# A change to a kernel

A Trainium2 kernel in raw Bass. Each change is traced through the code before it is run; then its result is given, and at the end why.

## The inputs

From the reference program:

~~~python
kernel_name = 'mk_adaln_d1_jaxref_r8_7fcaa9'
~~~

The reference program's inputs, by name, type and shape:

~~~text
L0_attn_x: float32 [8, 256, 256]
L0_attn_W_qkv: float32 [8192, 256]
L0_attn_W_z: float32 [4096, 256]
L0_attn_W_b: float32 [32, 256]
L0_attn_W_a: float32 [32, 256]
L0_attn_conv_w: float32 [8192, 4]
L0_attn_dt_bias: float32 [32]
L0_attn_A_log: float32 [32]
L0_attn_norm_w: float32 [128]
L0_attn_W_out: float32 [256, 4096]
L0_ffn_w_gate: float32 [256, 1024]
L0_ffn_w_up: float32 [256, 1024]
L0_ffn_w_down: float32 [1024, 256]
L0_c: float32 [8, 256]
L0_wmod: float32 [256, 1536]
~~~

## The kernel

This version passes the check below. Parts that the changes do not touch are left out, as marked.

~~~python
from collections import namedtuple
from contextlib import ExitStack
import concourse.bass as bass
from concourse import mybir
ALU = mybir.AluOpType
ACT = mybir.ActivationFunctionType
AXX = mybir.AxisListType.X
F32 = mybir.dt.float32
F16 = mybir.dt.float16
P = 128
HP = P // 2
B, T, C = 8, 256, 256
NK, PV = 16, 2
# ... lines 14 to 18 left out
NB = B // BG
# ... lines 20 to 23 left out
NT = B * CH
STEPS = NK * NB
# ... lines 26 to 29 left out
UNITS = NT
# ... lines 31 to 34 left out
W_SCALE = 64.0
Y_SCALE = P ** 0.5 / (2.0 * W_SCALE * W_SCALE)
BETA, EG, NEGP, BSUF, KINDS = 0, 1, 2, 3, 4
# ... lines 38 to 40 left out
def adaln_deltanet_ffn(nc, x, wh, nw, wba, dtb, alog, wgate, wup, wdown, cT, wmod, out):
    with ExitStack() as ctx:
        def sb(name, shape, dt=F32):
            return ctx.enter_context(nc.sbuf_tensor(name, shape, dt))
        S = {}
        def sig(name):
            if name not in S:
                S[name] = ctx.enter_context(nc.semaphore(name))
            return S[name]
        def need(eng, name, count):
            if count <= 0:
                return
            eng.wait_ge(sig(name), count)
        bank = [ctx.enter_context(nc.psum_tensor(f"bank{i}", [P, 512], F32)) for i in range(8)]
        bP, bB, bS, bL = bank[0:2], bank[2:4], bank[4:6], bank[6:8]
# ... lines 56 to 90 left out
        e_b = sb("e_b", [P, U, P + 1])
# ... lines 92 to 119 left out
        ba_exp, ba_neg, ba_one, ba_dt = (sol[:, i].rearrange("p (t h) -> p t h", h=NV) for i in range(2, 6))
        glog = sol[:, 0].rearrange("p (t h) -> p t h", h=NV)
        setup_pt = pt[:].rearrange("p r u s -> p (r u s)")
        wmod_a = setup_pt[:, 0:6 * C]
        wmod_b = cc[:].rearrange("p i t -> p (i t)")[:, 0:6 * C]
        wmod_sb = (wmod_a, wmod_b)
        small = kx[:].rearrange("p r g i s -> p (r g i s)")
        wba_sb = small[:, 0:CK * 2 * NV].rearrange("p (k h) -> p k h", k=CK)
        rows = small[0:1, 128:128 + 2 * NV]
        dtb_b = small[:, 192:192 + NV]
        expA = small[:, 224:224 + NV]
        cT_sb = small[:, 256:256 + CK * B].rearrange("p (k b) -> p k b", k=CK)
        c_th = small[:, 272:272 + CK * B].rearrange("p (k b) -> p k b", k=CK)
        silu_c = small[:, 288:288 + CK * B].rearrange("p (k b) -> p k b", k=CK)
        stats = small[:, 304:304 + 6 * NT].rearrange("p (t s) -> p t s", s=6)
        mv = small[:, 400:400 + 2 * NT].rearrange("p (t s) -> p t s", s=2)
        ve = small[:, 432:432 + NT]
        rstd = small[:, 448:448 + NT]
        mod_rows = v[0:B].rearrange("p r t v d -> p (r t v d)")[:, 0:6 * C]
        gate_raw = mod_rows.rearrange("p (h i c) -> p h i c", h=2, i=3)[:, :, 2, :]
        gate_rows, g_sign = (kn[0:B, i].rearrange("p t s -> p (t s)").rearrange("p (h c) -> p h c", h=2) for i in range(2))
        g_abs = sol[0:B, 5].rearrange("p (h c) -> p h c", h=2)
        blockrows = yl[:, :, 0, :]
        same = hm
        gate_store = nc.dram_tensor("gate_store", (B, 2 * C), F32, kind="Internal").ap()
        wg_raw = w_raw[:, 0:WCOLS]
        cc_flat = cc[:].rearrange("p i t -> p (i t)")
        wu_raw = cc_flat
        wd_sb = ae[:].rearrange("p i u s -> p (i u s)").rearrange("p (f c) -> p f c", c=C)
        wg_parts = [w16[:, 0, a].rearrange("p (k n) -> p k n", k=CK) for a in range(2)]
        wu_flat = [g_le[:].rearrange("p r u s -> p (r u s)"), yl[:, 0:2].rearrange("p l u s -> p (l u s)")]
        wu_parts = [w_.rearrange("p (k n) -> p k n", k=CK) for w_ in wu_flat]
        gates_a = pt[:].rearrange("p r u s -> p (r u s)").rearrange("p (g c) -> p g c", c=C)
        gates_f = sol[:, 0:4].rearrange("p i n -> p (i n)").rearrange("p (g c) -> p g c", c=C)
# ... lines 154 to 160 stand in the diff
        f_adj, f_part, f_keep = (yl[:, i].rearrange("p u s -> p (u s)").rearrange("p (i n) -> p i n", i=PLANES)
                                 for i in (2, 3, 4))
        f_two = flat(yl[:, 5])[:, 0:512].rearrange("p (i n) -> p i n", i=2)
        yo = [sol[:, 4][:, 0:C], sol[:, 4][:, C:2 * C]]
        f_stats = f_small[:, 0:6 * 8].rearrange("p (t s) -> p t s", s=6)
        f_mv = f_small[:, 48:64].rearrange("p (t s) -> p t s", s=2)
        f_ve = f_small[:, 64:72]
        f_rstd = f_small[:, 72:80]
        x_t = x.rearrange("(n t p) c -> n p t c", p=P, t=TL)
        out_t = out.rearrange("(n p) c -> n p c", p=P)
        def N(s):
            return s.hp * LOOP + s.i
        def head(s):
            return s.hp * 2 + s.i // NB
        def blk(s):
            return s.i % NB
        def par(s):
            return (s.i // NB) % 2
        def ring(s):
            return s.i % 2
        def head_cols(s):
            return slice(head(s) * PV, head(s) * PV + PV)
        def col(kind, s, t, p_):
            h = head(s) * PV + p_
            return cols[:, kind, blk(s) * TL + t, h:h + 1]
        def over_tiles(ap):
            return ap.unsqueeze(1).unsqueeze(1).broadcast_to([P, TL, PV, P])
        def by_tiles(ap):
            return ap.rearrange("p (t v) s -> p t v s", v=PV)
        def weights(s, part, lo, hi):
            return w16[:, par(s), part, lo:hi]
        def lags(i):
            return [Step(n // LOOP, n % LOOP) if 0 <= n < STEPS else None for n in range(i, i - MOST - 1, -1)]
        MOST = 3
        def all_steps(eng, body, last_bodies):
            for i in range(STEPS + 1):
                body(*lags(i))
            for i in range(STEPS + 1, STEPS + MOST):
# ... lines 199 to 217 left out
        def _(sp):
# ... lines 219 to 229 left out
            sp.wait_ge(sig("gate_rows"), 5)
            sp.dma_start(gate_store, gate_rows.rearrange("p h c -> p (h c)")).then_inc(sig("gate_dma"), 16)
# ... lines 232 to 246 left out
            sp.wait_ge(sig("vt_ps"), STEPS * 2)
            sp.wait_ge(sig("kq_ps"), STEPS)
            sp.wait_ge(sig("qh"), STEPS)
            sp.wait_ge(sig("ql"), STEPS)
            sp.dma_start(wu_raw, wup.rearrange("p k n -> p (k n)")).then_inc(sig("wu_dma"), 16)
            sp.wait_ge(sig("rr"), (STEPS - 1) * 4)
            sp.wait_ge(sig("u0_ps"), STEPS - 1)
            load_inputs(0)
            sp.wait_ge(sig("o1_ps"), STEPS - 1)
            load_gates(gates_a, 0, 0).then_inc(sig("f_ga"), 16)
            sp.wait_ge(sig("al"), STEPS)
            sp.wait_ge(sig("ah"), STEPS)
            sp.wait_ge(sig("eb"), STEPS)
            sp.dma_start(wd_sb, wdown).then_inc(sig("wd_dma"), 16)
            sp.wait_ge(sig("rr"), STEPS * 4)
            sp.wait_ge(sig("u0_ps"), STEPS)
            load_inputs(1)
            sp.wait_ge(sig("o1_ps"), STEPS)
# ... lines 265 to 276 left out
        def _(pool):
# ... lines 278 to 306 left out
            def layernorm_rstd(b):
                ts = slice(b * TL, b * TL + TL)
                pool.wait_ge(sig("ln_aggr"), (b + 1) * TL)
                gp.tensor_tensor(ve[:, ts], mv[:, ts, 1], eps[:, 0:TL], ALU.add).then_inc(sig("ln_eps"), 1)
# ... lines 311 to 324 left out
            def decay_operand(s):
# ... lines 326 to 329 left out
                ts = slice(blk(s) * TL, blk(s) * TL + TL)
# ... lines 331 to 346 left out
            def masked_beta(s):
                n = N(s)
                need(pool, "eb", n)
                if n == 0:
                    pool.wait_ge(sig("cols_ready"), COLS_READY)
                ts = slice(blk(s) * TL, blk(s) * TL + TL)
# ... lines 353 to 355 left out
            def decay_beta(s):
# ... lines 357 to 361 left out
                gp.tensor_tensor(e_b[:, :, 1:P + 1], e_raw, b_le[:], ALU.mult).then_inc(sig("eb"), 1)
# ... lines 363 to 375 left out
            def output_scale(s):
# ... lines 377 to 380 left out
                gp.tensor_tensor(osc[:, 0], oss[:], n2m[:, blk(s), 1].unsqueeze(2).broadcast_to([P, TL, PV]),
                                 ALU.add).then_inc(sig("osc"), 1)
# ... lines 383 to 400 left out
            def add_input(j):
                pool.wait_ge(sig("x2_mul"), j + 1)
                pool.wait_ge(sig(f"f_x_{j // TL % 2}"), (j // TL // 2 + 1) * 16)
                gp.tensor_tensor(y_acc[:, j], y_acc[:, j], x_f[j // TL % 2][:, j % TL], ALU.add).then_inc(sig("x2_ready"), 1)
            def hidden_rstd(j):
                pool.wait_ge(sig("ln_aggr"), NT + j + 1)
                need(pool, "xn", NT + j - 7 if j > 7 else 0)
                r_ = slice(j % 8, j % 8 + 1)
                gp.tensor_tensor(f_ve[:, r_], f_mv[:, j % 8, 1:2], eps[:, 0:1], ALU.add).then_inc(sig("ln_eps"), 1)
                pool.wait_ge(sig("ln_eps"), NB + j + 1)
                gp.tensor_tensor(f_rstd[:, r_], f_ve[:, r_], mhalf[:, 0:1], ALU.pow).then_inc(sig("ln_rstd"), 1)
            def hidden_low(j):
                b, ts = j // TL, slice(j % TL * P, j % TL * P + P)
                pool.wait_ge(sig("f_hi"), j + 1)
                gp.tensor_tensor(h16[:, 1, :, b, ts], h_f[:, j % 4], h16[:, 0, :, b, ts], ALU.subtract).then_inc(sig("f_lo"), 1)
            def add_residual(j):
                pool.wait_ge(sig("yo_mul"), j + 1)
                gp.tensor_tensor(yo[j % 2], yo[j % 2], y_acc[:, j], ALU.add).then_inc(sig("yo_ready"), 1)
# ... lines 419 to 455 left out
            for u in range(UNITS):
# ... lines 457 to 463 left out
            for j in range(UNITS - 3, UNITS):
                add_residual(j)
        @block.tensor
        def _(pe):
# ... lines 468 to 474 left out
            for n_ in range(3):
                for kk in range(CK):
                    ins = m(bank[3 + n_][0:B, :], silu_c[:, kk, :], wmod_sb[kk][:, n_ * 512:n_ * 512 + 512],
# ... lines 478 to 481 left out
            m(bank[2][:, 0:2 * NV], ones[0:1, :], rows).then_inc(sig("rows_ps"), 1)
            pe.wait_ge(sig("rows_upper"), NL)
            for i in range(NL):
                ins = m(bank[6 + i // 4][:, P * (i % 4):P * (i % 4) + P], blockrows[:, i, :], blockrows[:, i, :])
# ... lines 486 to 488 left out
            for k in range(CK):
                for i in range(6):
                    c_ = i * C + k * P
                    ins = tr(bank[2][:, (k * 6 + i) * B:(k * 6 + i + 1) * B], mod_rows[:, c_:c_ + P], ident[0:B, 0:B])
            ins.then_inc(sig("modT_ps"), 1)
            for b in range(NB):
                for k in range(CK):
# ... lines 496 to 499 left out
                    for t in range(TL):
                        ins = tr(bank[k][:, t * P:t * P + P], xn[b % 2][:, t, k * P:k * P + P], ident[:])
                    ins.then_inc(sig("xnT_ps"), 1)
                for bb in ([b - 1] if b > 0 else []) + ([b] if b == NB - 1 else []):
# ... lines 504 to 506 left out
                    for t in range(TL):
                        for k in range(CK):
                            n_ = bb * TL + t
                            ins = m(bank[4 + n_ // 8][:, (n_ % 8) * 2 * NV:(n_ % 8 + 1) * 2 * NV],
# ... lines 511 to 517 left out
            m(bank[3][:], le[:], gl)
            m(bank[6][:], lt[:], gl)
            m(bank[7][:], gt[:], gl).then_inc(sig("cum_ps"), 1)
# ... lines 521 to 536 left out
            def decay_product(h, s):
                need(pe, "g_le", N(s) * 2 + 2)
                us_ = slice(4 * h, 4 * h + 4)
# ... lines 540 to 712 left out
            def bank_turn_output(h, s0, s3):
                if s0:
                    need(pe, f"conv{2 + h}", N(s0) * 3 + 3)
                else:
                    need(pe, "zg", min((N(s3) + 1) * 2 + h + 1, STEPS * 2 - 1 + h))
# ... lines 718 to 829 left out
            def turn_hidden(j):
                pe.wait_ge(sig("xn"), NT + j + 1)
                bk = bank[7 - j // 2] if j < TL else bank[1]
                if j < TL:
                    pe.wait_ge(sig("x_ready"), STEPS * NL)
                    pe.wait_ge(sig("xt_ready"), STEPS * NL)
                    pe.wait_ge(sig("ym"), STEPS * NL)
                else:
                    pe.wait_ge(sig("ya"), STEPS * 2)
# ... lines 839 to 843 left out
            def expand(bk, parts, u):
                b, q, hh = u // TL, u // 2, u % 2
                ts = slice(q % BG * T, q % BG * T + T)
                for p_ in range(PLANES):
                    cols_ = slice(p_ * C + hh * P, p_ * C + hh * P + P)
# ... lines 849 to 853 left out
            def gate(u):
                pe.wait_ge(sig("f_lo"), (u // 2 + 1) * 2)
                pe.wait_ge(sig("w_lo"), NK * 4 + 4)
                if u == 0:
                    pe.wait_ge(sig("iv"), STEPS)
                    pe.wait_ge(sig("pt"), STEPS)
                    pe.wait_ge(sig("vv"), STEPS * 2)
                elif u == 1:
                    pe.wait_ge(sig("oo"), STEPS)
                    pe.wait_ge(sig("u1"), STEPS)
                need(pe, "f_silu", (u - 1) * 2)
                for ins in expand(bank[2 + u % 2 * 2:4 + u % 2 * 2], wg_parts, u):
                    ins.then_inc(sig("gate_ps"), 1)
            def up(u):
# ... lines 868 to 870 left out
                need(pe, "f_h", u * 2)
                for ins in expand(bank[6:8], wu_parts, u):
                    ins.then_inc(sig("up_ps"), 1)
            def down_part(j, hh, first, last):
                bk = bank[j % 2] if j >= NT - 4 else bank[0]
                u = j // 2 * 2 + hh
                need(pe, "f_s", u + 1)
                if first:
                    pe.wait_ge(sig("wd_dma"), 16)
                    pe.wait_ge(sig("ya"), STEPS * 2)
                    need(pe, "yo_mul", j - 1 if j > NT - 4 else j)
                s_ = f_s[u % 4].rearrange("p (i n) -> p i n", i=PLANES)
# ... lines 883 to 925 left out
            for u in range(UNITS):
                if 0 < u and u + 1 < UNITS:
# ... lines 928 to 937 left out
        def _(act):
            A = nc.scalar.activation
            act.wait_ge(sig("cond_dma"), 48)
            A(c_th, cT_sb, ACT.Tanh, scale=0.5).then_inc(sig("silu_c"), 1)
            for n_ in range(3):
                act.wait_ge(sig("mod_ps"), n_ + 1)
                A(mod_rows[:, n_ * 512:n_ * 512 + 512], bank[3 + n_][0:B, :], ACT.Copy).then_inc(sig("mod_copied"), 1)
            act.wait_ge(sig("rows_ps"), 1)
            A(expA, bank[2][:, NV:2 * NV], ACT.Exp).then_inc(sig("rows_ready"), 1)
            A(dtb_b, bank[2][:, 0:NV], ACT.Copy).then_inc(sig("rows_ready"), 1)
            act.wait_ge(sig("modT_ready"), 1)
            for b in range(NB):
                for k in range(CK):
                    act.wait_ge(sig("xnT_ps"), b * CK + k + 1)
                    for g in range(BG):
                        s_ = b * BG + g
                        A(hT[:, b, k, g * T:g * T + T], bank[k][:, g * T:g * T + T], ACT.Identity,
                          scale=modT[:, k * 6 + 1, s_:s_ + 1], bias=modT[:, k * 6, s_:s_ + 1]).then_inc(sig("hT"), 1)
                act.wait_ge(sig("hT"), (b + 1) * CK * BG)
                A(h16[:, 0, :, b, :], hT[:, b], ACT.Copy).then_inc(sig("h_high"), 1)
            act.wait_ge(sig("w_dma"), 16)
            for q in range(4):
                A(w16[:, 0, 0, q * 512:q * 512 + 512], w_raw[:, q * 512:q * 512 + 512], ACT.Copy,
                  scale=W_SCALE).then_inc(sig("w_hi"), 1)
            act.wait_ge(sig("ba_parts"), 2)
            A(ba_exp, ba_neg, ACT.Exp).then_inc(sig("ba_exp"), 1)
            A(ba_one, ba[:, :, 0:NV], ACT.Exp, scale=-1.0).then_inc(sig("ba_exp"), 1)
            act.wait_ge(sig("ba_exp"), 1)
            A(ba_neg, ba_exp, ACT.Ln, bias=1.0).then_inc(sig("ba_ln"), 1)
            act.wait_ge(sig("cum_ps"), 1)
            for i, bk in enumerate((bank[3], bank[6], bank[7])):
                ins = A(cols[:, EG + i], bk[:].rearrange("p (t h) -> p t h", h=NV), ACT.Exp)
            ins.then_inc(sig("cum_exp"), 1)
            def last_tap(i, s):
# ... lines 972 to 982 left out
                A(cc[:, i], bP[i % 2][:], ACT.Copy, scale=wc[:, par(s), i, 3:4]).then_inc(sig("tap"), 1)
            def split_weights(s):
# ... lines 985 to 994 left out
                A(w16[:, 1 - par(s), 0, q * 512:q * 512 + 512], w_raw[:, q * 512:q * 512 + 512], ACT.Copy,
                  scale=W_SCALE).then_inc(sig("w_hi"), 1)
            def squares(i, s):
# ... lines 998 to 1000 left out
                A(sq[:, i], grid(bB[i]), ACT.Square).then_inc(sig(f"sq{i}"), 1)
            def keys_normed(s):
# ... lines 1003 to 1008 left out
                for t in range(TL):
                    A(kn[:, ring(s), t], bB[0][:, t * P:t * P + P], ACT.Copy, scale=rn[:, t:t + 1]).then_inc(sig("kn"), 1)
            def keys_turned(s):
# ... lines 1012 to 1014 left out
                A(k16[:, 0], grid(bB[1]), ACT.Copy).then_inc(sig("kh"), 1)
            def queries_high(s):
# ... lines 1017 to 1020 left out
                A(q16[:, 0].rearrange("p t s -> p (t s)"), cc[:, 1], ACT.Copy).then_inc(sig("qh"), 1)
            def cross_kept(s):
# ... lines 1023 to 1026 left out
                A(kx[:, ring(s)].rearrange("p g i s -> p (g i) s"), grid(bB[1]), ACT.Copy).then_inc(sig("kx"), 1)
            def values_turned(p_, s):
# ... lines 1029 to 1032 left out
                A(v[:, ring(s), :, p_], grid(bB[p_]), ACT.Copy).then_inc(sig("vv"), 1)
            def decay_exp(h, s):
                n = N(s)
                need(act, "e_ps", n * 2 + h + 1)
                need(act, "eb", n)
                A(e_raw[:, 4 * h:4 * h + 4], grid(bP[h]), ACT.Exp).then_inc(sig("ex"), 1)
            def high_half(s):
# ... lines 1040 to 1042 left out
                A(a_hi[:], at, ACT.Copy).then_inc(sig("ah"), 1)
            def inverse_odds(s):
                n = N(s)
                need(act, "h_ps", (n - 1) * 2)
                A(odds(inv[:, ring(s)]), ident16[:].rearrange("p (b h) -> p b h", h=2)[:, :, 1].unsqueeze(1)
                  .broadcast_to([P, U, HP]), ACT.Copy).then_inc(sig("io"), 1)
            def inverse_left(l, s):
                need(act, "left_ps", N(s) * NL + l + 1)
                A(lefts(inv[:, ring(s)], l), halves(bL[0], l), ACT.Copy).then_inc(sig("x_ready"), 1)
            def inverse_right(l, s):
                need(act, "right_ps", N(s) * NL + l + 1)
                A(rights(invT[:, ring(s)], l), halves(bL[1], l), ACT.Copy).then_inc(sig("xt_ready"), 1)
            def refined(s):
                n = N(s)
                need(act, "u1_ps", n)
                for h in range(2):
                    need(act, "tm_ps", n * 2 + h + 1)
                    A(tt[:, 4 * h:4 * h + 4], grid(bS[h]), ACT.Copy).then_inc(sig("tt"), 1)
            def first_scaled(s):
# ... lines 1062 to 1067 left out
                for g in range(BG):
                    for p_ in range(PV):
                        c_ = (g * PV + p_) * P
                        A(us[:, c_:c_ + P], bS[0][:, c_:c_ + P], ACT.Copy,
                          scale=col(BSUF, s, 2 * g, p_)).then_inc(sig("us"), 1)
            def first_kept(s):
# ... lines 1074 to 1076 left out
                A(u0, bS[0][:], ACT.Copy).then_inc(sig("u0"), 1)
            def first_output(s):
# ... lines 1079 to 1081 left out
                A(o[:].rearrange("p (g c) v d -> p g c (v d)", c=CH)[:, :, 0, :],
                  bS[0][:].rearrange("p (g n) -> p g n", g=BG), ACT.Copy).then_inc(sig("o0"), 1)
            def query_part(s):
# ... lines 1085 to 1087 left out
                for g in range(BG):
                    for p_ in range(PV):
                        c_ = (g * PV + p_) * P
                        A(qs[:, c_:c_ + P], bS[0][:, c_:c_ + P], ACT.Copy,
                          scale=col(EG, s, 2 * g + 1, p_)).then_inc(sig("qs"), 1)
            def second_kept(s):
# ... lines 1094 to 1096 left out
                A(u1, bS[1][:], ACT.Copy).then_inc(sig("u1"), 1)
            def output_squares(s):
# ... lines 1099 to 1103 left out
                A(osq[:], o[:].rearrange("p t v d -> p (t v) d"), ACT.Square).then_inc(sig("osq"), 1)
            def z_tanh(h, s):
                n = N(s)
                need(act, "z_ps", n * 2 + h + 1)
                need(act, "zg", (n - 1) * 2 + h + 1)
                A(zth[:, 2 * h:2 * h + 2].rearrange("p t d -> p (t d)"), bP[h][:], ACT.Tanh,
                  scale=0.5 / W_SCALE).then_inc(sig("z_tanh"), 1)
            def output_high(h, s):
                n = N(s)
                need(act, "gt_ps", n * 2 + h + 1)
                need(act, "y_ps", (n - 1) * 2 + h + 1)
                A(goT16[:, 0, 4 * h:4 * h + 4], grid(bP[h]), ACT.Copy, scale=nw_sb[:, 0:1]).then_inc(sig("gh"), 1)
            def gate_weights_high():
                act.wait_ge(sig("w_dma"), (NK + 1) * 16)
                need(act, "y_ps", (STEPS - NB) * 2)
                need(act, "z_ps", (STEPS - NB) * 2)
                for q in range(4):
                    qs_ = slice(q * 512, q * 512 + 512)
                    A(w16[:, 0, 0, qs_], wg_raw[:, qs_], ACT.Copy, scale=W_SCALE).then_inc(sig("w_hi"), 1)
            def up_weights_high(lo, hi):
                act.wait_ge(sig("wu_dma"), 16)
                need(act, "e_ps", STEPS * 2)
                for q in range(lo, hi):
                    qs_ = slice(q * 512, q * 512 + 512)
                    A(wu_flat[0][:, qs_], wu_raw[:, qs_], ACT.Copy, scale=W_SCALE).then_inc(sig("w_hi"), 1)
            def hidden_turned(j):
                b, g, ts = j // TL, j // CH, slice(j % TL * P, j % TL * P + P)
                act.wait_ge(sig("f_xnT_ps"), j + 1 if j >= TL else (j // 2 + 1) * 2)
                need(act, "f_lo", j - 3)
                if j == 0:
                    act.wait_ge(sig("n2"), STEPS * 2)
                    act.wait_ge(sig("z_ps"), STEPS * 2)
                bk = bank[7 - j // 2] if j < TL else bank[1]
                for k in range(CK):
                    c_ = (j % 2) * C + k * P
                    A(h_f[:, j % 4, k], bk[:, c_:c_ + P], ACT.Identity, scale=modT[:, k * 6 + 4, g:g + 1],
# ... lines 1140 to 1153 stand in the diff
                A(f_rank_in, f_h[u % 2], ACT.Abs).then_inc(sig("f_abs"), 1)
            def body(s0, s1, s2, s3):
                if s0:
                    last_tap(0, s0)
                if s2:
                    inverse_left(4, s2)
                if s0:
                    split_weights(s0)
                    last_tap(1, s0)
                if s2:
                    inverse_right(4, s2)
                if s1:
                    cross_kept(s1)
                if s2:
                    inverse_left(5, s2)
                if s1:
                    values_turned(0, s1)
                    values_turned(1, s1)
                    inverse_odds(s1)
                    if not s0:
                        gate_weights_high()
                if s2:
                    inverse_right(5, s2)
                if s0:
                    last_tap(2, s0)
                if s2:
                    refined(s2)
                if s0:
                    last_tap(3, s0)
                if s2:
                    first_scaled(s2)
                if s0:
                    squares(0, s0)
                if s2:
                    first_kept(s2)
                if s0:
                    squares(1, s0)
                if s1:
                    inverse_left(0, s1)
                    inverse_right(0, s1)
                if s2:
                    first_output(s2)
                if s3:
                    output_high(0, s3)
                    output_high(1, s3)
                if s2:
                    query_part(s2)
                    second_kept(s2)
                if s1:
                    inverse_left(1, s1)
                if s0:
                    keys_normed(s0)
                    decay_exp(0, s0)
                    decay_exp(1, s0)
                    keys_turned(s0)
                if s2:
                    output_squares(s2)
                if s1:
                    inverse_right(1, s1)
                    inverse_left(2, s1)
                    inverse_right(2, s1)
                if s0:
                    queries_high(s0)
                if s1:
                    z_tanh(0, s1)
                    inverse_left(3, s1)
                if s0:
                    high_half(s0)
                if s1:
                    inverse_right(3, s1)
# ... lines 1224 to 1230 stand in the diff
                    inverse_left(5, s2)
                    inverse_right(5, s2)
                    up_weights_high(0, 2)
                    refined(s2)
                    up_weights_high(2, 4)
                    first_scaled(s2)
                    first_kept(s2)
                    first_output(s2)
                    hidden_turned(0)
                    hidden_turned(1)
                output_high(0, s3)
                output_high(1, s3)
                if s2:
                    query_part(s2)
                    second_kept(s2)
                    hidden_turned(2)
                    hidden_turned(3)
                    output_squares(s2)
            all_steps(act, body, last_bodies)
# ... lines 1250 to 1256 stand in the diff
                    magnitude(u + 1)
        @block.vector
        def _(dve):
            V = nc.vector
            def silu_condition():
                dve.wait_ge(sig("silu_c"), 1)
                V.tensor_scalar(c_th, c_th, 1.0, 0.5, ALU.add, ALU.mult).then_inc(sig("silu_c"), 1)
                dve.wait_ge(sig("silu_c"), 2)
                V.tensor_tensor(silu_c, c_th, cT_sb, ALU.mult).then_inc(sig("silu_c"), 1)
            def layernorm_stats(b):
                dve.wait_ge(sig(f"x_dma_{b}"), 16)
                for t in range(TL):
                    V.bn_stats(stats[:, b * TL + t, :], x_in[b][:, t, :]).then_inc(sig("ln_stats"), 1)
                dve.wait_ge(sig("ln_stats"), (b + 1) * TL)
                for t in range(TL):
                    V.bn_aggr(mv[:, b * TL + t, :], stats[:, b * TL + t, :]).then_inc(sig("ln_aggr"), 1)
            def layernorm(b):
                dve.wait_ge(sig("ln_rstd"), b + 1)
                need(dve, "xnT_ps", (b - 1) * CK)
                for t in range(TL):
                    n_ = b * TL + t
                    V.tensor_scalar(xn[b % 2][:, t, :], x_in[b][:, t, :], mv[:, n_, 0:1], rstd[:, n_:n_ + 1],
                                    ALU.subtract, ALU.mult).then_inc(sig("xn"), 1)
            def modulation():
                dve.wait_ge(sig("modT_ps"), 1)
                V.tensor_copy(modT[:], bank[2][:, 0:CK * 6 * B].rearrange("p (m b) -> p m b", b=B)).then_inc(sig("modT_copied"), 1)
                dve.wait_ge(sig("modT_copied"), 1)
                plus = modT[:].rearrange("p (k h i) b -> p (k h) i b", k=CK, h=2)[:, :, 1, :]
                V.tensor_scalar(plus, plus, 1.0, None, ALU.add).then_inc(sig("modT_ready"), 1)
            def level_masks():
                dve.wait_ge(sig("same_ps"), 1)
                dve.wait_ge(sig("same_ends"), 2)
                for i in range(NL):
                    V.tensor_copy(same[:, i + 1, :], bank[6 + i // 4][:, P * (i % 4):P * (i % 4) + P]).then_inc(sig("same_ready"), 1)
                dve.wait_ge(sig("same_ready"), NL)
                for i in range(7):
                    V.tensor_tensor(mask[:, i, :], same[:, i, :], same[:, i + 1, :], ALU.subtract).then_inc(sig("mask_steps"), 1)
            def level_masks_diagonal():
                dve.wait_ge(sig("mask_steps"), 15)
                for i in range(7):
                    V.tensor_tensor(mask[:, i, :], mask[:, i, :], ident16[:], ALU.add).then_inc(sig("mask_done"), 1)
                V.scalar_tensor_tensor(maskT1[:], ident16[:], 2.0, maskT1[:], ALU.mult, ALU.subtract).then_inc(sig("mask_done"), 1)
                for u in range(U):
                    V.tensor_copy(yl[:, :, u], ident16[:].unsqueeze(1).broadcast_to([P, NL, P])).then_inc(sig("yl_ready"), 1)
            def low_hidden(b):
                dve.wait_ge(sig("h_high"), b + 1)
                V.tensor_tensor(h16[:, 1, :, b, :], hT[:, b], h16[:, 0, :, b, :], ALU.subtract).then_inc(sig("h_split"), 1)
            def guard_gates():
                dve.wait_ge(sig("mod_copied"), 3)
                V.tensor_scalar(g_sign, gate_raw, 0.0, 2.0, ALU.is_ge, ALU.mult).then_inc(sig("gate_rows"), 1)
                V.scalar_tensor_tensor(g_abs, gate_raw, -1.0, gate_raw, ALU.mult, ALU.max).then_inc(sig("gate_rows"), 1)
                dve.wait_ge(sig("gate_rows"), 2)
                V.tensor_scalar(g_sign, g_sign, -1.0, None, ALU.add).then_inc(sig("gate_rows"), 1)
# ... lines 1310 to 1316 stand in the diff
                    V.tensor_copy(ba[:, 8 * i:8 * i + 8], bank[4 + i][:].rearrange("p (t h) -> p t h", h=2 * NV)).then_inc(sig("ba_copied"), 1)
                dve.wait_ge(sig("ba_copied"), 2)
                dve.wait_ge(sig("rows_ready"), 2)
                av = ba[:, :, NV:2 * NV]
                V.tensor_tensor(av, av, dtb_b.unsqueeze(1).broadcast_to([P, NT, NV]), ALU.add).then_inc(sig("ba_shift"), 1)
                dve.wait_ge(sig("ba_shift"), 1)
                V.scalar_tensor_tensor(ba_neg, av, -1.0, av, ALU.mult, ALU.min).then_inc(sig("ba_parts"), 1)
                V.tensor_scalar(ba_dt, av, 0.0, None, ALU.max).then_inc(sig("ba_parts"), 1)
                dve.wait_ge(sig("ba_exp"), 2)
                V.tensor_scalar(ba_one, ba_one, 1.0, None, ALU.add).then_inc(sig("ba_steps"), 1)
                dve.wait_ge(sig("ba_parts"), 2)
                dve.wait_ge(sig("ba_ln"), 1)
                V.tensor_tensor(ba_dt, ba_dt, ba_neg, ALU.add).then_inc(sig("ba_steps"), 1)
                dve.wait_ge(sig("ba_steps"), 2)
                V.scalar_tensor_tensor(glog, ba_dt, -1.0, expA.unsqueeze(1).broadcast_to([P, NT, NV]), ALU.mult,
                                       ALU.mult).then_inc(sig("g_log"), 1)
                V.reciprocal(cols[:, BETA], ba_one).then_inc(sig("beta"), 1)
                dve.wait_ge(sig("g_log"), 1)
                V.tensor_copy(g_cols[:, 0], glog).then_inc(sig("g_cols"), 1)
                dve.wait_ge(sig("g_cols"), 1)
                V.tensor_tensor(g_cols[:, 1], glog, g_cols[:, 0], ALU.subtract).then_inc(sig("g_cols"), 1)
                dve.wait_ge(sig("cum_exp"), 1)
                V.tensor_scalar(cols[:, NEGP], cols[:, NEGP], -1.0, None, ALU.mult).then_inc(sig("cols_ready"), 1)
                dve.wait_ge(sig("beta"), 1)
                V.scalar_tensor_tensor(cols[:, BSUF], cols[:, BSUF], KQ_SCALE ** -2, cols[:, BETA], ALU.mult,
                                       ALU.mult).then_inc(sig("cols_ready"), 1)
                dve.wait_ge(sig("cols_ready"), 2)
                V.tensor_scalar(cols[:, BETA], cols[:, BETA], KQ_SCALE ** -2, None, ALU.mult).then_inc(sig("cols_ready"), 1)
                dve.wait_ge(sig("cols_ready"), 3)
                dve.wait_ge(sig("g_cols"), 2)
            silu_condition()
            layernorm_stats(0)
            layernorm(0)
            modulation()
            layernorm_stats(1)
# ... lines 1352 to 1363 left out
            for q in range(4):
                V.scalar_tensor_tensor(w16[:, 0, 1, q * 512:q * 512 + 512], w_raw[:, q * 512:q * 512 + 512], W_SCALE,
                                       w16[:, 0, 0, q * 512:q * 512 + 512], ALU.mult,
                                       ALU.subtract).then_inc(sig("w_lo"), 1)
            def tap_weights(to):
                raw = w_raw[:, WCOLS:].rearrange("p (b j) -> p b j", j=TAPS)
                V.tensor_scalar(wc[:, to, 0], raw[:, 0], 1.0 / W_SCALE, None, ALU.mult)
                V.tensor_scalar(wc[:, to, 1], raw[:, 1], KQ_SCALE / W_SCALE, None, ALU.mult)
                V.tensor_scalar(wc[:, to, 2:4], raw[:, 2:4], 1.0 / W_SCALE, None, ALU.mult).then_inc(sig("wc"), 1)
# ... lines 1373 to 1376 left out
            def convolve(i, j, s):
# ... lines 1378 to 1384 left out
                V.scalar_tensor_tensor(dst, src, wc[:, par(s), i, 3 - j:4 - j], dst, ALU.mult,
                                       ALU.add).then_inc(sig(f"conv{i}"), 1)
            def squared_norms(i, s):
                n = N(s)
                need(dve, f"sq{i}", n + 1)
                V.tensor_reduce(n2[:, blk(s), i], sq[:, i], AXX, ALU.add).then_inc(sig("n2"), 1)
# ... lines 1391 to 1399 left out
            def split_weights(s):
# ... lines 1401 to 1404 left out
                qs_ = slice(q * 512, q * 512 + 512)
                V.scalar_tensor_tensor(w16[:, to, 1, qs_], w_raw[:, qs_], W_SCALE, w16[:, to, 0, qs_], ALU.mult,
# ... lines 1407 to 1413 left out
            def decayed_keys(s):
                n = N(s)
                need(dve, "kk_ps", n + 1)
                need(dve, "eb", n + 1)
# ... lines 1418 to 1422 left out
            def decayed_queries(s):
                n = N(s)
                need(dve, "kq_ps", n + 1)
                need(dve, "eb", n + 1)
# ... lines 1427 to 1430 left out
            def unit_system(s):
# ... lines 1432 to 1435 left out
                V.tensor_tensor(a1[:, ring(s)], at, ident16[:].unsqueeze(1).broadcast_to([P, U, P]),
                                ALU.add).then_inc(sig("a1"), 1)
# ... lines 1438 to 1460 left out
            def second_rest(s):
# ... lines 1462 to 1464 left out
                for g in range(BG):
                    for p_ in range(PV):
                        c_, t = (g * PV + p_) * P, 2 * g + 1
                        V.scalar_tensor_tensor(rr[:, c_:c_ + P], bS[1][:, c_:c_ + P],
                                               col(NEGP, s, t, p_), v[:, ring(s), t, p_],
                                               ALU.mult, ALU.add).then_inc(sig("rr"), 1)
            def second_output(s):
# ... lines 1472 to 1476 left out
                V.tensor_tensor(o[:].rearrange("p (g c) v d -> p g c (v d)", c=CH)[:, :, 1, :],
                                bS[0][:].rearrange("p (g n) -> p g n", g=BG), qs.rearrange("p (g n) -> p g n", g=BG),
                                ALU.add).then_inc(sig("oo"), 1)
            def output_sums(s):
# ... lines 1481 to 1483 left out
                V.tensor_reduce(oss[:].rearrange("p t v -> p (t v)"), osq[:], AXX, ALU.add).then_inc(sig("oss"), 1)
            def z_gate(h, s):
# ... lines 1486 to 1488 left out
                V.scalar_tensor_tensor(zg[:, 2 * h:2 * h + 2].rearrange("p t d -> p (t d)"),
                                       zth[:, 2 * h:2 * h + 2].rearrange("p t d -> p (t d)"), 1.0, bP[h][:],
                                       ALU.add, ALU.mult).then_inc(sig("zg"), 1)
# ... lines 1492 to 1496 left out
            def add_output(h, s):
                n = N(s)
                need(dve, "y_ps", n * 2 + h + 1)
                dst = y_acc[:, blk(s) * TL + 2 * h:blk(s) * TL + 2 * h + 2].rearrange("p t c -> p (t c)")
                if head(s) == 0:
                    V.tensor_copy(dst, bP[h][:]).then_inc(sig("ya"), 1)
                else:
                    need(dve, "ya", (n - NB) * 2 + h + 1)
                    V.tensor_tensor(dst, dst, bP[h][:], ALU.add).then_inc(sig("ya"), 1)
            def gate_weights_low(q):
                dve.wait_ge(sig("w_hi"), NK * 4 + q + 1)
                qs_ = slice(q * 512, q * 512 + 512)
                V.scalar_tensor_tensor(w16[:, 0, 1, qs_], wg_raw[:, qs_], W_SCALE, w16[:, 0, 0, qs_], ALU.mult,
                                       ALU.subtract).then_inc(sig("w_lo"), 1)
            def up_weights_low(q):
                dve.wait_ge(sig("w_hi"), NK * 4 + 4 + q + 1)
                need(dve, "left_ps", STEPS * NL)
                need(dve, "right_ps", STEPS * NL)
                qs_ = slice(q * 512, q * 512 + 512)
                V.scalar_tensor_tensor(wu_flat[1][:, qs_], wu_raw[:, qs_], W_SCALE, wu_flat[0][:, qs_], ALU.mult,
                                       ALU.subtract).then_inc(sig("w_lo"), 1)
            def gated(j):
                dve.wait_ge(sig("ya"), (STEPS - NB + j // TL + 1) * 2)
                dve.wait_ge(sig("f_ga"), (j // 8 + 1) * 16)
                V.scalar_tensor_tensor(y_acc[:, j], y_acc[:, j], Y_SCALE, gates_a[:, j // CH], ALU.mult,
                                       ALU.mult).then_inc(sig("x2_mul"), 1)
            def hidden_stats(j):
                dve.wait_ge(sig("x2_ready"), j + 1)
                need(dve, "ln_rstd", NB + j - 7 if j > 7 else 0)
                V.bn_stats(f_stats[:, j % 8], y_acc[:, j]).then_inc(sig("ln_stats"), 1)
                dve.wait_ge(sig("ln_stats"), NT + j + 1)
                V.bn_aggr(f_mv[:, j % 8], f_stats[:, j % 8]).then_inc(sig("ln_aggr"), 1)
            def hidden_normed(j):
                dve.wait_ge(sig("ln_rstd"), NB + j + 1)
                if j == 0:
                    dve.wait_ge(sig("w_lo"), NK * 4 + 4)
# ... lines 1533 to 1548 stand in the diff
                    hs = slice(hf * 512, hf * 512 + 512)
                    dve.wait_ge(sig("f_silu"), u * 2 + hf + 1)
                    dve.wait_ge(sig("up_ps"), u * 2 + hf + 1)
                    V.tensor_tensor(f_h[u % 2][:, hs], f_gate[:, hs], bank[6 + hf][:], ALU.mult).then_inc(sig("f_h"), 1)
            def compare(u):
                dve.wait_ge(sig("f_abs"), u + 1)
                need(dve, "f_keep", u)
                a4 = f_rank_in.rearrange("p (f n) -> p f n", f=PLANES)
                V.tensor_tensor(f_adj[:, 1:4], a4[:, 0:3], a4[:, 1:4], ALU.is_ge).then_inc(sig("f_adj"), 1)
                V.tensor_tensor(f_adj[:, 0], a4[:, 0], a4[:, 3], ALU.is_lt).then_inc(sig("f_adj"), 1)
                V.tensor_tensor(f_two, a4[:, 0:2], a4[:, 2:4], ALU.is_ge).then_inc(sig("f_adj"), 1)
            def count(u):
                dve.wait_ge(sig("f_adj"), u * 3 + 3)
                V.scalar_tensor_tensor(f_part[:, 0:2], f_adj[:, 1:3], -1.0, f_two, ALU.add,
                                       ALU.add).then_inc(sig("f_part"), 1)
                V.tensor_tensor(f_part[:, 2], f_adj[:, 3], f_two[:, 0], ALU.subtract).then_inc(sig("f_part"), 1)
                V.tensor_tensor(f_part[:, 3], f_adj[:, 0], f_two[:, 1], ALU.subtract).then_inc(sig("f_part"), 1)
                dve.wait_ge(sig("f_part"), u * 3 + 3)
                need(dve, "f_s", u)
                V.tensor_tensor(f_keep, f_part, f_adj, ALU.subtract).then_inc(sig("f_keep"), 1)
            def select(u):
                if u == 0:
                    dve.wait_ge(sig("zo"), STEPS)
                elif u == 1:
                    dve.wait_ge(sig("go"), STEPS)
                dve.wait_ge(sig("f_keep"), u + 1)
                need(dve, "down_ps", (u // 2 - 1) * 2)
                h4 = f_h[u % 2].rearrange("p (f n) -> p f n", f=PLANES)
                s4 = f_s[u % 4].rearrange("p (f n) -> p f n", f=PLANES)
                V.scalar_tensor_tensor(s4, f_keep, 0.0, h4, ALU.is_ge, ALU.mult).then_inc(sig("f_s"), 1)
            def gate_down(j):
                dve.wait_ge(sig("down_ps"), j + 1)
                dve.wait_ge(sig("f_gf"), 32)
                need(dve, f"out_dma_{j % 2}", j // 2 * 16)
                bk = bank[j % 2] if j >= NT - 4 else bank[0]
                V.tensor_tensor(yo[j % 2], bk[:, (j % 2) * C:(j % 2) * C + C], gates_f[:, j // CH],
                                ALU.mult).then_inc(sig("yo_mul"), 1)
            def body(s0, s1, s2, s3):
# ... lines 1587 to 1621 left out
                    level_rows(1, s1)
                if s3:
                    output_low(0, s3)
                    output_low(1, s3)
                if s2:
                    second_output(s2)
                if s0:
                    split_weights(s0)
                if s1:
                    if not s0:
                        gate_weights_low(2)
                        gate_weights_low(3)
                    level_rows(2, s1)
                if s0:
                    keys_low(s0)
                if s2:
                    output_sums(s2)
                if s3:
                    add_output(0, s3)
                    add_output(1, s3)
                if s1:
                    level_rows(3, s1)
                if s0:
                    decayed_keys(s0)
                if s1:
                    z_gate(0, s1)
                if s0:
                    unit_system(s0)
                if s1:
                    level_rows(4, s1)
                    z_gate(1, s1)
                    if not s0:
                        for j in range(TL):
                            gated(j)
                if s0:
# ... lines 1657 to 1663 stand in the diff
                    level_rows(5, s2)
                    correction(s2)
                    for j in range(TL):
                        hidden_stats(j)
                    for j in range(TL):
                        hidden_normed(j)
                    up_weights_low(0)
                    up_weights_low(1)
                    second_rest(s2)
                    up_weights_low(2)
                    up_weights_low(3)
                output_low(0, s3)
                output_low(1, s3)
                if s2:
                    second_output(s2)
                    output_sums(s2)
                add_output(0, s3)
                add_output(1, s3)
                if s2:
                    gated(TL)
            all_steps(dve, body, last_bodies)
            for u in range(UNITS):
                if u >= 3:
                    gate_down(u - 3)
# ... lines 1688 to 1696 stand in the diff
                if u + 1 < UNITS:
                    hidden_product(u + 1)
                count(u)
                if u + 5 < NT:
                    hidden_stats(u + 5)
                select(u)
            for j in range(UNITS - 2, UNITS):
                gate_down(j)
_OUT = (B, T, C)
def kernel(**inputs):
    import numpy as np
    import concourse.bacc as bacc
    from concourse.bass_utils import run_bass_kernel_spmd
    a = {k.replace("L0_", ""): np.asarray(v) for k, v in inputs.items()}
    qd = NK * P
    def rows128(w):
        return np.ascontiguousarray(w.reshape(-1, P, w.shape[1]).transpose(1, 0, 2))
    def planes(w):
        return w.reshape(FF // 4, 4, -1).transpose(1, 0, 2).reshape(FF, -1)
    wq, cw = a["attn_W_qkv"], a["attn_conv_w"]
    heads = []
    for h in range(NK):
        vs = slice(h * PV * P, (h + 1) * PV * P)
        q, k, vv = wq[h * P:(h + 1) * P], wq[qd + h * P:qd + (h + 1) * P], wq[2 * qd:][vs]
        cv = cw[2 * qd:][vs]
        taps = [cw[qd + h * P:qd + (h + 1) * P], cw[h * P:(h + 1) * P], cv[:P], cv[P:]]
        heads.append(np.concatenate([rows128(np.concatenate([k, q, vv], 0).T).reshape(P, -1),
                                     rows128(a["attn_W_z"][vs].T).reshape(P, -1),
                                     rows128(a["attn_W_out"].T[vs]).reshape(P, -1),
                                     np.stack(taps, 1).reshape(P, -1)], 1))
    arrays = {
        "x": a["attn_x"].reshape(B * T, C),
        "wh": np.stack(heads),
        "nw": a["attn_norm_w"].reshape(P, 1),
# ... lines 1731 to 1746 left out
~~~

## The check

Each version is built for the chip and then run in the instruction-level simulator with its race detector on. The run must end, and the outputs must be finite and agree with the reference within bounds. A version can fail by a data race, a semaphore race, a deadlock, NaN or inf, wrong values, a read of memory that it has not written, or a refusal by the build. The simulator fills memory that was never written with NaN and refuses most reads of bytes that still belong to an earlier tile. The race detector takes semaphore waits and drains, with what follows from them, as order. Queue order serves between TensorE's matmuls and transposes, except in the row-tile case below; on another engine it does not order a compute instruction's write after an earlier compute instruction's read, whatever the distance. It also counts as data races, when nothing orders them, two engines on one PSUM bank and 32-partition quadrant, reads included; two matmuls from different row tiles of one tiling mode into one bank and quadrant; and two Pool instructions in which different Q7 cores both read or both write the same 16 partitions, the cores being counted from each operand's start partition. A wait on an engine's compute instruction covers its earlier compute instructions. Most reads of SBUF or PSUM bytes last written under another tensor's name are refused, padding included.

## Change 1, to the kernel above

~~~diff
--- before.py
+++ after.py
@@ -154,7 +154,7 @@
         x_f = [v[:, i].rearrange("p t v d -> p (t v d)").rearrange("p (t c) -> p t c", c=C) for i in range(2)]
         xn_f = w_raw[:, 0:WCOLS].rearrange("p (t c) -> p t c", c=C)
         h_f = sq[:].rearrange("p r t s -> p (r t s)").rearrange("p (t k s) -> p t k s", k=CK, s=P)
-        f_rank_in, f_th = cc_flat[:, 0:1024], cc_flat[:, 1024:2048]
+        f_rank_in = cc_flat[:, 0:1024]
         f_gate = flat(b_le[:])
         f_h = [flat(e_b[:])[:, 0:1024], kn[:].rearrange("p r t s -> p (r t s)")]
         f_s = [o[:].rearrange("p t v d -> p (t v d)"), flat(osq[:]), flat(zth[:]), flat(zg[:])]
@@ -1140,14 +1140,15 @@
                       bias=modT[:, k * 6 + 3, g:g + 1]).then_inc(sig("f_hT"), 1)
                 act.wait_ge(sig("f_hT"), (j + 1) * CK)
                 A(h16[:, 0, :, b, ts], h_f[:, j % 4], ACT.Copy).then_inc(sig("f_hi"), 1)
-            def gate_tanh(u):
+            def gate_silu(u):
                 if u == 0:
                     act.wait_ge(sig("w_lo"), NK * 4 + 8)
-                need(act, "f_silu", u * 2)
+                    act.wait_ge(sig("eb"), STEPS)
+                need(act, "f_h", u * 2)
                 for hf in range(2):
                     act.wait_ge(sig("gate_ps"), u * 2 + hf + 1)
-                    A(f_th[:, hf * 512:hf * 512 + 512], bank[2 + u % 2 * 2 + hf][:], ACT.Tanh,
-                      scale=0.5 / W_SCALE).then_inc(sig("f_tanh"), 1)
+                    A(f_gate[:, hf * 512:hf * 512 + 512], bank[2 + u % 2 * 2 + hf][:], ACT.Silu,
+                      scale=1.0 / W_SCALE).then_inc(sig("f_silu"), 1)
             def magnitude(u):
                 need(act, "f_adj", u * 3)
                 act.wait_ge(sig("f_h"), u * 2 + 2)
@@ -1224,7 +1225,7 @@
                     z_tanh(1, s1)
             def last_bodies(s0, s1, s2, s3):
                 if not s2:
-                    gate_tanh(0)
+                    gate_silu(0)
                 if s2:
                     inverse_left(4, s2)
                     inverse_right(4, s2)
@@ -1250,7 +1251,7 @@
             magnitude(0)
             for u in range(UNITS):
                 if u + 1 < UNITS:
-                    gate_tanh(u + 1)
+                    gate_silu(u + 1)
                 if 0 < u < NT - 3:
                     hidden_turned(u + 3)
                 if u + 1 < UNITS:
@@ -1310,7 +1311,7 @@
                 dve.wait_ge(sig("gate_rows"), 3)
                 V.scalar_tensor_tensor(gate_rows, g_abs, GUARD, g_sign, ALU.max, ALU.mult).then_inc(sig("gate_rows"), 1)
                 dve.wait_ge(sig("gate_rows"), 4)
-                V.tensor_scalar(gate_rows[:, 1], gate_rows[:, 1], 0.5 / (W_SCALE * W_SCALE), None, ALU.mult).then_inc(sig("gate_rows"), 1)
+                V.tensor_scalar(gate_rows[:, 1], gate_rows[:, 1], 1.0 / W_SCALE, None, ALU.mult).then_inc(sig("gate_rows"), 1)
             def decay_columns():
                 dve.wait_ge(sig("ba_ps"), NB)
                 for i in range(2):
@@ -1533,16 +1534,9 @@
                 need(dve, "f_xnT_ps", j - 7)
                 V.tensor_scalar(xn_f[:, j % 8], y_acc[:, j], f_mv[:, j % 8, 0:1], f_rstd[:, j % 8:j % 8 + 1],
                                 ALU.subtract, ALU.mult).then_inc(sig("xn"), 1)
-            def silu(u):
-                if u == 0:
-                    dve.wait_ge(sig("eb"), STEPS)
-                for hf in range(2):
-                    dve.wait_ge(sig("f_tanh"), u * 2 + hf + 1)
-                    hs = slice(hf * 512, hf * 512 + 512)
-                    V.scalar_tensor_tensor(f_gate[:, hs], f_th[:, hs], 1.0, bank[2 + u % 2 * 2 + hf][:], ALU.add,
-                                           ALU.mult).then_inc(sig("f_silu"), 1)
             def hidden_product(u):
                 need(dve, "f_abs", u - 1)
+                need(dve, "f_s", u - 1)
                 if u == 1:
                     dve.wait_ge(sig("knt_ps"), STEPS)
                 for hf in range(2):
@@ -1657,7 +1651,6 @@
                     decayed_queries(s0)
             def last_bodies(s0, s1, s2, s3):
                 if not s2:
-                    silu(0)
                     hidden_stats(TL)
                     hidden_product(0)
                 if s2:
@@ -1688,9 +1681,7 @@
                 if u + 5 < NT:
                     gated(u + 5)
                 compare(u)
-                if u + 1 < UNITS:
-                    silu(u + 1)
-                else:
+                if u + 1 == UNITS:
                     gate_down(u - 2)
                 if u + 4 < NT:
                     hidden_normed(u + 4)
~~~

### Trace

1. Hunks in the diff's order.
 - Aliases: `f_th` (`cc_flat[:, 1024:2048]`) is dropped; `f_rank_in` keeps columns 0:1024.
 - ACT `gate_tanh` becomes `gate_silu`: it writes `f_gate` (over `b_le`) from banks 2 to 5, increments `f_silu`, and waits on `eb` and `f_h`.
 - Two call sites on ACT are renamed.
 - `gate_rows[:, 1]` factor: `0.5 / (W_SCALE * W_SCALE)` becomes `1.0 / W_SCALE`.
 - DVE `silu` is deleted, with its waits on `eb` and `f_tanh`; `hidden_product` gains `need(dve, "f_s", u - 1)`.
 - DVE `last_bodies` loses `silu(0)`.
 - The DVE tail loop loses `silu(u + 1)`; `else` becomes `if u + 1 == UNITS`.

2. Scale arithmetic. Let the gate bank hold 64g and the up bank 64p. The old code gave (tanh(g/2)+1)·64g = 128·silu(g), times 64p = 8192·silu(g)·p. The gate row multiplied by 0.5/4096 = 1/8192. The new code gives `Silu` of 64g/64 = silu(g), times 64p, and the gate row multiplies by 1/64. Both equal silu(g)·p times the guarded gate. `GUARD` is applied before the factor in both versions. The rows of `gate_rows[:, 0]` are not scaled and still meet `Y_SCALE` in `gated`. The algebra agrees.

3. Do the ranks depend on scale? `compare` uses only `is_ge` and `is_lt` between magnitudes of the same unit, and `select` multiplies by a kept flag. A uniform factor of 1/128 changes neither. `f_h[0]` lies over `e_b`, which is fp32 by the default of `sb`, so no small value is flushed there. The declarations of `o`, `zth`, `zg` and `ae` are left out.

4. Operand legality. `A(f_gate[:, ...], bank[...][:], ACT.Silu, scale=1.0 / W_SCALE)`: [128, 512] fp32 from one PSUM bank into SBUF, immediate scale. The Trainium skill, "ScalarE: Activation LUTs", lists `Silu` among the functions and has the back end place a table load before a function outside the active set. The other functions in the tail are Identity, Copy and Abs, by that page cheap fillers of every set. Using a further table here costs time only. The skill gives no precision figure for `Silu`.

5. Does `f_gate` overwrite live `b_le`? The printed reader is Pool's `gp.tensor_tensor(e_b[:, :, 1:P + 1], e_raw, b_le[:], ALU.mult).then_inc(sig("eb"), 1)`. The new writer waits `act.wait_ge(sig("eb"), STEPS)` at u = 0, so all 32 steps (16 heads, two blocks, if `NB` is 2) of that read have completed. The wait moved with the write. Pool raises `eb` in its work for new steps, which does not depend on the tail, so it can always be met. Left-out lines could hold further users of `b_le`; none is printed.

6. `f_gate` reuse, by trips.
 - u = 0: `need(act, "f_h", 0)` is no wait; halves raise `f_silu` to 1 and 2. `hidden_product(0)` waits for 1 and 2 and raises `f_h` to 1 and 2.
 - u = 1: ACT waits `f_h` ≥ 2, so both reads by unit 0 are finished before the overwrite. `f_silu` becomes 3, 4.
 - u = 7: ACT waits 14, meaning `hidden_product(6)` is complete; DVE then waits `f_silu` 15 and 16.
 - u = 15: ACT waits 30, DVE waits 31 and 32.
 The ACT write after an earlier ACT write is ordered through the same `f_h`, since DVE had waited for `f_silu`.

7. Can the new `f_h` wait close a cycle? On ACT, `magnitude(u)` precedes `gate_silu(u + 1)` and already waits `act.wait_ge(sig("f_h"), u * 2 + 2)`. That equals the new count (u + 1)·2. The new wait is already met when reached, for u+1 = 1 with 2 as for u+1 = 15 with 30. It blocks nothing further.

8. PSUM banks. PE `gate(u)` reuses `bank[2 + u % 2 * 2]` after `need(pe, "f_silu", (u - 1) * 2)`. For u = 2 that is 2: both ACT reads of banks 2 and 3 by unit 0 are done. For u = 15 it is 28, unit 13 done. Formerly DVE was the last reader; now ACT is the only one and it makes the increment itself. `gate(u + 1)` needs only `f_silu` of unit u - 1, so PE can run ahead as before. ACT reads banks 2 to 5 while DVE reads 6 and 7; no bank is shared.

9. Semaphore ownership. All printed increments of `f_silu` come from ACT now, one engine, two per unit, so intermediate values name fixed halves. `f_tanh` has no printed waiter left: its only one sat in the deleted `silu`. No printed use of `f_th` remains.

10. `f_h` buffers. `hidden_product(2)` rewrites `f_h[0]`. Readers are `magnitude(0)` on ACT, closed by `need(dve, "f_abs", 1)`, and `select(0)` on DVE itself. DVE queue order does not serve for a write after a read, and `count(0)` waits `f_s` 0 only. The added `need(dve, "f_s", 1)` closes it. In the loop, `select(0)` is issued in trip 0 and `hidden_product(2)` in trip 1, so the wait is met by earlier work. At u = 15 it asks 14, `select(13)`, issued in trip 13; the product is issued in trip 14.

11. First write of `f_h[0]` over `e_b`. The deleted DVE `eb` wait also stood before this. `decayed_keys` and `decayed_queries` of the last step wait `eb` = STEPS on DVE, and `f_silu` from ACT now follows ACT's own wait. Reads of `e_b` by DVE must have finished: the ACT stream waits `w_lo` = NK·4+8, a late DVE increment, before raising `f_silu`. The Trainium skill, "VectorE: DVE Perf Modes", says DRAIN is no data fence, so issue order alone proves nothing. But the check lets a wait on a compute instruction cover that engine's earlier compute instructions, and `w_lo` comes after both decay functions.

12. `f_rank_in` over `cc`. `magnitude(0)` overwrites `wu_raw` columns. `up_weights_low(3)` is the last reader of `wu_raw` and raises `w_lo` to NK·4+8; `gate_silu(0)` retains that wait. ACT's own reads precede through `w_hi`. Later trips use `need(act, "f_adj", u * 3)`.

13. `hidden_stats(TL)` now comes first in the not-`s2` body. It waits `x2_ready` ≥ 5, and `gated(4)` was issued at the end of the `s2` body with `ya` at STEPS·2 behind it. It needs nothing from the removed `silu`. Likewise `hidden_normed(u + 4)` has its own `ln_rstd` and `f_xnT_ps` waits.

14. End of the loop: at u = 15, `gate_down(12)`, then `gate_down(13)` under the new condition, then 14 and 15 afterwards. Each of 0 to 15 occurs once, as before.

15. Weighing. No data race, count mismatch or cycle appears. The riskiest new access is ACT's rewrite of `f_gate` while DVE multiplies from it; `need(act, "f_h", u * 2)` closes it, with `eb` at the first unit. Residual doubt rests on the accuracy of `Silu`, which feeds a ranking, and on left-out lines. The forecast is that the version passes.

Verdict before the run: it passes the check (chance of passing: 82 in 100).

### Result

The version passed the check. It also gave the right result on a Trainium2 chip.

## Why change 1 passed

A near version failed with a data race:

~~~text
RaceCondition: Single-core race (core 0)
WRITE(e_b) without proper synchronization with prior op READ(e_b) which is DVE instruction #2883, but this WRITE is only synchronized with DVE instructions through #2882.
Prior Instruction I-47090 : DVE TensorScalarPtr wait:S[f_keep]>=1 out=[dt.float32@o_set:[[1024, 128], [1, 1024]]] in=[dt.float16@yl_set+4096:[[6144, 128], [1, 1024]], 0, dt.float32@e_b_set:[[1032, 128], [1, 1024]]] op0=AluOpType.is_ge reverse0=False op1=AluOpType.mult reverse1=False apply_transpose=False is_tensor_scalar_addr=False is_scalar_tensor_tensor=True is_tensor_tensor_scan=False negate_second_output=False  update:S[f_s]++1
[cut]
~~~

From that version to this one:

~~~diff
--- before.py
+++ after.py
@@ -1537,4 +1537,5 @@
             def hidden_product(u):
                 need(dve, "f_abs", u - 1)
+                need(dve, "f_s", u - 1)
                 if u == 1:
                     dve.wait_ge(sig("knt_ps"), STEPS)
~~~

The easiest place to break is the reuse of `f_h[0]`, which lies over `e_b`. `select(0)` reads it as `h4`, and `hidden_product(2)`, the next writer, is also on DVE.

Before the change, `hidden_product(u + 1)` waited for `f_silu` increments made by DVE's own `silu(u + 1)`. That was issued after `select(u - 1)`, and a wait on an engine's compute instruction covers its earlier compute instructions. Now ACT raises `f_silu`. Besides `gate_ps` from PE, `gate_silu(u + 1)` waits on `f_h`, that is on `hidden_product(u)`, which is issued before `select(u - 1)`. The cover ends too early.

`need(dve, "f_s", u - 1)` restores it: for u = 2 it waits `f_s` ≥ 1, raised by `select(0)`; for u = 15 it waits 14, raised by `select(13)`.

The near version lacks exactly this line. Its message names the read I-47090: wait `f_keep` ≥ 1, input `e_b`, update `f_s`. That is `select(0)`. The write to `e_b` is ordered only through DVE #2882, one short of #2883. The writing instruction is not printed; in the printed code the first write to `f_h[0]` after `select(0)` is in `hidden_product(2)`.

The deciding rule is the check's: queue order on DVE does not order a write after an earlier read. The near version on a chip: not run.

The trace in hindsight. The forecast was right. Step 10 decided it: `f_abs` covers ACT's read, and the added `f_s` wait covers the read by `select`. Steps 6 and 8 close the reuse of `f_gate` and of banks 2 to 5; step 5 closes the first write over `b_le`. Step 13 is false in one detail: when `gated(4)` is issued, the last `add_output` before it is that of step STEPS - 2, so `ya` reaches only (STEPS - 1)·2. With `NB` = 4 the wait in `gated(4)` is (STEPS - 2)·2, which is met; a wait for STEPS·2 there would block DVE before its own last `add_output`. The doubt about the accuracy of `Silu` feeding the ranking (steps 4 and 15) is settled for these inputs by the simulator and the chip result. Step 5 assumed `NB` is 2, which is wrong: `first_scaled` and `first_kept` fill and copy a 512-column bank as BG·PV·P, so `BG` is 2, `NB` is 4 and `STEPS` is 64, not 32; its argument holds with `STEPS` as written. It left open unprinted users of `b_le`; step 3 left some declarations open. The pass shows no fault from these.

To carry over. When a producer moves from DVE to another engine, find which earlier DVE reads its semaphore used to cover for a later DVE write, and check that another wait, here `f_s`, now covers them.
